# A change to a kernel

A Trainium2 kernel in raw Bass. Each change is traced through the code before it is run; then its result is given, and at the end why.

## The inputs

The reference program's inputs, by name, type and shape:

~~~text
x: float32 [4, 256, 256]
ctx_1024: float32 [4, 256, 128]
g_xattn: float32 [1]
g_ffn: float32 [1]
L0_xattn_in_proj_w: float32 [256, 128]
L0_xattn_conv_w: float32 [256, 4]
L0_xattn_conv_b: float32 [256]
L0_xattn_x_proj_w: float32 [40, 256]
L0_xattn_dt_proj_w: float32 [256, 8]
L0_xattn_dt_proj_b: float32 [256]
L0_xattn_A_log: float32 [256, 16]
L0_xattn_D: float32 [256]
L0_ffn_gate_w: float32 [256, 8]
L0_ffn_gate_b: float32 [8]
L0_ffn_expert_w: float32 [8, 256, 256]
L0_ffn_expert_b: float32 [8, 256]
~~~

## The kernel

This version passes the check below. Parts that the changes do not touch are left out, as marked.

~~~python
from contextlib import ExitStack
import concourse.bass as bass
from concourse import mybir
F32 = mybir.dt.float32
BF16 = mybir.dt.bfloat16
U32 = mybir.dt.uint32
ALU = mybir.AluOpType
ACT = mybir.ActivationFunctionType
P = 128
NB = 4
L = 256
DC = 4
DI = 256
DM = 128
NS = 16
DR = 8
NE = 8
H = DI // P
STRIP = 32
NJ = P // STRIP
GC = P // NS
NK = STRIP // GC
SB = H * NK
STEPS = NB * SB
NT = L // P
XD = DR + 2 * P
BANK = 512
JB = BANK // L
NU = NJ // JB
PARTS = 3
EPS = 1e-5
RESET = 1.0e30
A_LEAST = 1e-27
PAIR = 2
UNITS = NT * NE
WORK = 2
PE_AHEAD = 2
ACT_AHEAD = 2
DA_RING = 4
DU_RING = 3
RING = 7
DIRECT = 2
SUM_LAG = 2
COLS = {}
_at = 0
for _name, _n in (("conv_w", H * DC), ("conv_b", H), ("dt_b", H), ("a_log", H * NK * NJ), ("d", H), ("g", 2),
                  ("gate_b", NE), ("gate_w", 2 * NE), ("iota", NE), ("power", NB * H)):
    COLS[_name] = slice(_at, _at + _n)
    _at += _n
NCOLS = _at
FIRST = (("dt_lo", 0), ("b_rep", 0), ("dt0", 0), ("dt1", 0), ("c_rep", 0), ("dt_lo", 1), ("b_rep", 1))
PREPARE = (("dt_lo", -26), ("b_rep", -25), ("c_rep", -24), ("dt0", -22), ("dt1", -22), ("soft", -20), ("delta", -19),
           ("high", -18), ("rest", -17), ("mid", -12), ("low", -9))
PREPARE_1 = (("c_rep", 0), ("dt0", 0), ("dt1", 0), ("soft", 0), ("delta", 3), ("high", 4), ("rest", 5), ("mid", 7),
             ("low", 8))
Z_AT = (("z_exp", 6), ("z", 13))
FINISH = (("gate", 3), ("yt", 4), ("residual", 4), ("normalize", 6), ("xt", 7), ("logits", 9), ("choose", 9))
UNITS_FROM = 10
UNITS_IN = 13
FINISH_LAG = 4
AHEAD = (("yt", 3), ("residual", 1), ("normalize", 2), ("xt", 0), ("logits", 1), ("choose", 1))
def bank_of(b, unit):
    return NU * SB * (b + 1) + UNITS_FROM + unit * UNITS_IN // UNITS
def summed_late(b, tile):
    return bank_of(b, tile * NE + NE - 1) + FINISH_LAG >= NU * STEPS
def extra(b, unit):
    tile, e = divmod(unit, NE)
    late = summed_late(b, tile)
    return {NE // 2 - 1: [("fold_late" if late else "fold", b, tile)],
            NE - 1: [("combine" if late else "sum", b, tile)]}.get(e, [])
def schedule():
    banks = NU * SB
    last = NB * banks
    at = [[] for _ in range(last + 1)]
    for b in range(NB):
        for name, bank in Z_AT:
            at[banks * b + bank].append((name, b))
    for b in range(1, NB):
        for name, bank in PREPARE_1 if b == 1 else PREPARE:
            at[(0 if b == 1 else banks * b) + bank].append((name, b))
    left = []
    for b in range(NB - 1):
        for name, bank in FINISH:
            at[banks * (b + 1) + bank].append((name, b))
        for unit in range(UNITS):
            here = [("expert", b, unit)] + extra(b, unit)
            bank = bank_of(b, unit)
            if bank < last:
                at[bank] += here
            else:
                left += here
        for tile in range(NT):
            if not summed_late(b, tile):
                at[bank_of(b, tile * NE + NE - 1) + FINISH_LAG].append(("finish", b, tile))
    b = NB - 1
    tail = at[last]
    tail.append(("gate", b))
    for name, ahead in AHEAD:
        tail += left[:ahead] + [(name, b)]
        left = left[ahead:]
    tail += left
    for unit in range(UNITS):
        tail += [("expert", b, unit)] + extra(b, unit)
    return at
SCHEDULE = schedule()
def flamingo_block(nc, ctxt, inpt, xpt, dtwt, vecs, ident_in, pick_in, gather_in, direct_in, x_in, ew_in, eb_in, out):
    es = ExitStack()
    with es:
        def sb(name, shape, dt=F32):
            return es.enter_context(nc.sbuf_tensor(name, shape, dt))
        def pb(name, shape):
            return es.enter_context(nc.psum_tensor(name, shape, F32))
        def sem(name):
            return es.enter_context(nc.semaphore(name))
        turn = nc.dram_tensor("turn", (NB, PARTS, 2, H, P, L), BF16).ap()
        ctx = sb("ctx", [P, NB * L])
        w_in = sb("w_in", [P, DI])
        w_xp = sb("w_xp", [P, H, XD])
        w_dt = sb("w_dt", [DR, DI])
        vec = sb("vec", [P, NCOLS])
        ident = sb("ident", [P, P])
        spread = sb("spread", [PARTS * STRIP, NK, P], BF16)
        gather = sb("gather", [P, NK, STRIP])
        direct = sb("direct", [P, DIRECT, NJ, P])
        xs = sb("xs", [P, NB, H, L])
# ... lines 126 to 133 left out
        stats = sb("stats", [P, NB * H, 6])
# ... lines 135 to 140 left out
        eb_rest = sb("eb_rest", [P, NE * DI // P])
        eb_rows = sb("eb_rows", [P, NE * DI], BF16)
        ones = sb("ones", [P, P], BF16)
        conv = sb("conv", [P, H, NB * L])
        u = sb("u", [P, NB, H, L])
        dt_lo = sb("dt_lo", [DR, 2, L])
        b_rep = sb("b_rep", [P, 3, L])
        c_rep = sb("c_rep", [P, 3, L])
# ... lines 149 to 157 left out
        stack = sb("stack", [PARTS * STRIP, 2, 2, H * NJ, L], BF16)
        da = sb("da", [P, DA_RING, BANK])
        state = sb("state", [P, RING, NJ * L])
        yz = ctx[:, 0:H * L].rearrange("p (h l) -> p h l", h=H)
        skip = sb("skip", [P, H, P])
        x1 = sb("x1", [P, NB, NT, DI])
        stats2 = sb("stats2", [P, NB, NT, 6])
# ... lines 165 to 171 left out
        logits = sb("logits", [P, NT, NE])
# ... lines 173 to 179 left out
        delta_ps = pb("delta_ps", [P, 2, BANK])
        du_ps = pb("du_ps", [P, DU_RING, BANK])
        y_ps = pb("y_ps", [P, H, L])
        work = pb("work", [P, WORK, BANK])
        ld_ctx = [sem(f"ld_ctx{q}") for q in range(NB // PAIR)]
        ld_w, ld_xp, ld_vec, ld_sel, ld_x = sem("ld_w"), sem("ld_xp"), sem("ld_vec"), sem("ld_sel"), sem("ld_x")
        ld_direct = sem("ld_direct")
        ld_eb, ld_ew, eb_moved = sem("ld_eb"), sem("ld_ew"), sem("eb_moved")
        turned_out = [sem(f"turned_out{part}") for part in range(PARTS)]
        turned_in = [sem(f"turned_in{n}") for n in range(H + NB - 1)]
        stored = sem("stored")
        ones_made, eb_split, eb_cleared = sem("ones_made"), sem("eb_split"), sem("eb_cleared")
        z_vars, z_rstd, z_bias = sem("z_vars"), sem("z_rstd"), sem("z_bias")
        z_normed, z_exped, z_lned = sem("z_normed"), sem("z_exped"), sem("z_lned")
        z_sigmoid, z_gated = sem("z_sigmoid"), sem("z_gated")
        tanh_done, a_exped, a_made = sem("tanh_done"), sem("a_exped"), sem("a_made")
        in_ready, tap_done, conv_done = sem("in_ready"), sem("tap_done"), sem("conv_done")
        u_done = sem("u_done")
        sp_abs_done, sp_exped, sp_lned = sem("sp_abs_done"), sem("sp_exped"), sem("sp_lned")
        vals_done, high_done, rest_done, mid_done, low_done = (
            sem("vals_done"), sem("high_done"), sem("rest_done"), sem("mid_done"), sem("low_done"))
        work_ready = sem("work_ready")
# ... lines 202 to 204 left out
        scanned, scaled, summed = sem("scanned"), sem("scaled"), sem("summed")
# ... lines 206 to 208 left out
        masks_done, res_done = sem("masks_done"), sem("res_done")
        sum_step, experts_summed = sem("sum_step"), sem("experts_summed")
        dve_step, skip_made = sem("dve_step"), sem("skip_made")
        def in_bank(q, h):
            return (delta_ps[:, 0, :], delta_ps[:, 1, :], du_ps[:, 0, :], du_ps[:, 1, :])[q * H + h]
        def v(name, i=None):
            s = vec[:, COLS[name]]
            return s if i is None else s[:, i:i + 1]
# ... lines 217 to 219 left out
        def enlist(*item):
            order[item] = len(order)
        for task in all_tasks:
            kind, b = task[0], task[1]
            if kind in ("dt_lo", "b_rep", "c_rep", "dt0", "dt1"):
                enlist(kind, b)
            elif kind == "yt":
                for t in range(NT):
                    enlist("yt", b, t)
            elif kind == "xt":
# ... lines 230 to 235 left out
        def open_slot(pe, *item):
            k = order[item]
            if k >= WORK:
                pe.wait_ge(work_free[k % WORK], k // WORK)
            return work[:, k % WORK, 0:L]
        def await_slot(eng, *item):
            eng.wait_ge(work_ready, order[item] + 1)
            return work[:, order[item] % WORK, 0:L]
        def await_read(eng, *item):
            k = order[item]
            eng.wait_ge(work_free[k % WORK], k // WORK + 1)
        def free_of(*item):
            return work_free[order[item] % WORK]
        def halves_of(b):
            return [slice(h, h + 1) for h in range(H)] if b == 0 else [slice(0, H)]
        def parcels(b, n=None):
            return (0 if b == 0 else H + b - 1) + (len(halves_of(b)) if n is None else n + 1)
        def relu_of(b, t, first, end):
            return relus[:, (b * NT + t) % 2, first * DI:end * DI]
        block = es.enter_context(nc.Block())
        @block.sync
        def _(sp):
            sp.dma_start(w_in[:], inpt).then_inc(ld_w, 16)
            for q in range(NB // PAIR):
                cols = slice(q * PAIR * L, (q + 1) * PAIR * L)
                sp.dma_start(ctx[:, cols], ctxt[:, cols]).then_inc(ld_ctx[q], 16)
            sp.dma_start(w_xp[:], xpt).then_inc(ld_xp, 16)
            sp.dma_start(w_dt[:], dtwt).then_inc(ld_xp, 16)
            sp.dma_start(spread[:], pick_in).then_inc(ld_sel, 16)
            sp.dma_start(gather[:], gather_in).then_inc(ld_sel, 16)
            sp.dma_start(direct[:], direct_in).then_inc(ld_direct, 16)
            sp.dma_start(ident[:], ident_in).then_inc(ld_sel, 16)
            def turn_parts(b):
                if b >= 2:
                    sp.wait_ge(delta_ready, NU * SB * (b - 1))
                    sp.wait_ge(du_ready, NU * SB * (b - 1))
                for n, hs in enumerate(halves_of(b)):
                    for part, done in enumerate((high_done, mid_done, low_done)):
                        sp.wait_ge(done, parcels(b, n))
                        sp.dma_start(turn[b, part, :, hs].rearrange("v h p l -> p v h l"),
                                     parts[:, b % 2, part, :, hs]).then_inc(turned_out[part], 16)
                        if part:
                            gather_part(b, n, hs, part - 1)
                    gather_part(b, n, hs, PARTS - 1)
            def gather_part(b, n, hs, part):
                sp.wait_ge(turned_out[part], 16 * parcels(b, n))
                for which in range(2):
                    source = turn[b, part, which, hs].rearrange("h (j c) l -> c (h j) l", c=STRIP)
                    groups = slice(hs.start * NJ, hs.stop * NJ)
                    sp.dma_start(stack[part * STRIP:(part + 1) * STRIP, b % 2, which, groups],
                                 source).then_inc(turned_in[parcels(b, n) - 1], 16)
            def store(b, t):
                sp.wait_ge(res_done, b * NT + t + 1)
                sp.dma_start(out[b, t * P:(t + 1) * P, :], x1[:, b, t, :]).then_inc(stored, 16)
            turn_parts(0)
            sp.dma_start(ew[:], ew_in).then_inc(ld_ew, 16)
            sp.wait_ge(eb_split, 5)
            sp.wait_ge(eb_cleared, 1)
            for part in range(PARTS):
                sp.dma_start(eb_rows[part:part + 1, :], ebp[:, part, :]).then_inc(eb_moved, 16)
            for tasks in SCHEDULE:
                for task in tasks:
                    if task[0] == "low":
                        turn_parts(task[1])
                    if task[0] in ("combine", "finish"):
                        store(task[1], task[2])
            for arrived in turned_in:
                sp.wait_ge(arrived, 16 * PARTS * 2)
            sp.wait_ge(stored, 16 * NB * NT)
        @block.gpsimd
        def _(pool):
# ... lines 307 to 331 left out
            def low(b, n=0):
                hs = halves_of(b)[n]
                pool.wait_ge(mid_done, parcels(b, n))
                if b >= 2:
                    pool.wait_ge(turned_out[2], 16 * parcels(b - 2))
                nc.gpsimd.tensor_tensor(parts[:, b % 2, 2, :, hs], vals_rest[:, :, hs], parts[:, b % 2, 1, :, hs],
                                        ALU.subtract).then_inc(low_done, 1)
# ... lines 339 to 361 left out
            def fold(b, t):
                for e in (NE // 2 - 2, NE // 2 - 1):
                    await_read(pool, "expert", b, t * NE + e)
                nc.gpsimd.tensor_tensor(relu_of(b, t, 0, 2), relu_of(b, t, 0, 2), relu_of(b, t, 2, 4),
                                        ALU.add).then_inc(sum_step, 1)
# ... lines 367 to 383 left out
            def scale_states(i):
                b = i // SB
                pool.wait_ge(scanned, NU * (i + 1))
                c_wide = c_rep[:, b % 3, :].rearrange("p (a l) -> p a l", a=1).broadcast_to([P, NJ, L])
                strips = state[:, i % RING, :].rearrange("p (j l) -> p j l", j=NJ)
                nc.gpsimd.tensor_tensor(strips, strips, c_wide,
                                        ALU.mult).then_inc(scaled, 1)
# ... lines 391 to 402 left out
        @block.scalar
        def _(act):
            act.dma_start(vec[:], vecs).then_inc(ld_vec, 16)
            act.dma_start(xs[:], x_in.rearrange("b (h p) l -> p (b h) l", p=P)).then_inc(ld_x, 16)
            act.dma_start(eb[:], eb_in).then_inc(ld_eb, 16)
            nc.scalar.preload_act_table_set("silu_and_others")
            act.wait_ge(ld_vec, 16)
            nc.scalar.activation(tanh_g[:], v("g"), ACT.Tanh).then_inc(tanh_done, 1)
            for q in range(NB // PAIR):
                for h in range(H):
                    act.wait_ge(in_ready, H * q + h + 1)
                    nc.scalar.activation(conv[:, h, q * PAIR * L:(q + 1) * PAIR * L], in_bank(q, h), ACT.Identity,
                                         bias=v("conv_b", h), scale=v("conv_w", h * DC + DC - 1)).then_inc(tap_done, 1)
            def exp_delta(m):
                act.wait_ge(delta_ready, m + 1)
                if m >= DA_RING:
                    act.wait_ge(scanned, m - DA_RING + 1)
                for j in range(JB):
                    at = m % (NU * SB) * JB + j
                    cols = slice(j * L, (j + 1) * L)
                    ins = nc.scalar.activation(da[:, m % DA_RING, cols], delta_ps[:, m % 2, cols], ACT.Exp,
                                               scale=a_neg[:, at:at + 1])
                ins.then_inc(da_ready, 1)
            def activate_u(b):
                act.wait_ge(conv_done, H * (b // PAIR + 1))
                nc.scalar.activation(u[:, b], conv[:, :, b * L:(b + 1) * L], ACT.Silu).then_inc(u_done, 1)
            def exp_z(b):
                act.wait_ge(z_bias, 1)
                if b:
                    act.wait_ge(z_gated, b)
                if b >= 2:
                    act.wait_ge(yz_done, b - 1)
                for h in range(H):
                    t = b * H + h
                    ins = nc.scalar.activation(z_norm[:, h, :], xs[:, b, h, :], ACT.Identity, scale=rstd[:, t:t + 1],
                                               bias=neg_mean_rstd[:, t:t + 1])
                ins.then_inc(z_normed, 1)
                act.wait_ge(z_normed, b + 1)
                nc.scalar.activation(gate_z[:, b % 2], z_norm[:], ACT.Exp, scale=-1.0).then_inc(z_exped, 1)
                act.wait_ge(z_exped, b + 1)
                nc.scalar.activation(gate_z[:, b % 2], gate_z[:, b % 2], ACT.Ln, bias=1.0).then_inc(z_lned, 1)
                act.wait_ge(z_lned, b + 1)
                nc.scalar.activation(gate_z[:, b % 2], gate_z[:, b % 2], ACT.Exp, scale=-1.0).then_inc(z_sigmoid, 1)
            def copy_dt_lo(b):
                ps = await_slot(act, "dt_lo", b)
                nc.scalar.activation(dt_lo[:, b % 2, :], ps[0:DR, :], ACT.Copy).then_inc(free_of("dt_lo", b), 1)
            def copy_rep(name, rep, b):
                if b >= 3:
                    act.wait_ge(dbu_done, NU * SB * (b - 2))
                    act.wait_ge(scaled, SB * (b - 2))
                ps = await_slot(act, name, b)
                nc.scalar.activation(rep[:, b % 3, :], ps, ACT.Copy).then_inc(free_of(name, b), 1)
            def soften(h, b):
                ps = await_slot(act, f"dt{h}", b)
                if b:
                    act.wait_ge(vals_done, parcels(b - 1))
                nc.scalar.activation(sp_abs[:, h, :], ps, ACT.Abs, bias=v("dt_b", h)).then_inc(sp_abs_done, 1)
                nc.scalar.activation(sp_relu[:, h, :], ps, ACT.Relu, bias=v("dt_b", h)).then_inc(
                    free_of(f"dt{h}", b), 1)
            def soft(b):
                for n, hs in enumerate(halves_of(b)):
                    soften_exp(b, n, hs)
            def soften_exp(b, n, hs):
                act.wait_ge(sp_abs_done, H * b + hs.stop)
                nc.scalar.activation(sp_exp[:, hs], sp_abs[:, hs], ACT.Exp, scale=-1.0).then_inc(sp_exped, 1)
                act.wait_ge(sp_exped, parcels(b, n))
                nc.scalar.activation(sp_ln[:, hs], sp_exp[:, hs], ACT.Ln, bias=1.0).then_inc(sp_lned, 1)
            def high(b, n=0):
                hs = halves_of(b)[n]
                act.wait_ge(vals_done, parcels(b, n))
                if b >= 2:
                    act.wait_ge(turned_out[0], 16 * parcels(b - 2))
                nc.scalar.activation(parts[:, b % 2, 0, :, hs], vals[:, :, hs], ACT.Copy).then_inc(high_done, 1)
            def mid(b, n=0):
                hs = halves_of(b)[n]
                act.wait_ge(rest_done, parcels(b, n))
                if b >= 2:
                    act.wait_ge(turned_out[1], 16 * parcels(b - 2))
                nc.scalar.activation(parts[:, b % 2, 1, :, hs], vals_rest[:, :, hs], ACT.Copy).then_inc(mid_done, 1)
            def normalize(b):
                act.wait_ge(x1_bias, b + 1)
                for t in range(NT):
                    if b:
                        await_read(act, "xt", b - 1, t)
                    nc.scalar.activation(xn[:, t, :], x1[:, b, t, :], ACT.Identity, scale=rstd2[:, b, t:t + 1],
                                         bias=bias2[:, b, t:t + 1]).then_inc(xn_done, 1)
            def copy_xnt(b):
                for t in range(NT):
                    ps = await_slot(act, "xt", b, t)
                    nc.scalar.activation(xnt[:, b, t], ps.rearrange("p (k c) -> p k c", k=2), ACT.Copy).then_inc(
                        free_of("xt", b, t), 1)
# ... lines 494 to 499 left out
                ps = await_slot(act, "expert", b, unit)
                nc.scalar.activation(relus[:, tile % 2, e * DI:(e + 1) * DI], ps, ACT.Relu,
                                     scale=mask[:, b, unit // NE, e:e + 1]).then_inc(free_of("expert", b, unit), 1)
            run = {"z_exp": exp_z, "dt_lo": copy_dt_lo,
                   "b_rep": lambda b: copy_rep("b_rep", b_rep, b), "c_rep": lambda b: copy_rep("c_rep", c_rep, b),
                   "dt0": lambda b: soften(0, b), "dt1": lambda b: soften(1, b), "soft": soft, "high": high,
                   "mid": mid, "normalize": normalize, "xt": copy_xnt, "expert": expert}
            activate_u(0)
            activate_u(1)
            run["dt_lo"](0)
            run["b_rep"](0)
            act.wait_ge(ld_sel, 48)
            for h in range(H):
                nc.scalar.activation(skip[:, h, :], ident[:], ACT.Copy, scale=v("d", h)).then_inc(skip_made, 1)
            activate_u(2)
            activate_u(3)
            nc.scalar.preload_act_table_set("natural_log_exp_and_others")
            nc.scalar.activation(a_exp[:], v("a_log"), ACT.Exp).then_inc(a_exped, 1)
            for n, hs in enumerate(halves_of(0)):
                run[f"dt{n}"](0)
                soften_exp(0, n, hs)
            for name in ("c_rep",):
                run[name](0)
            act.wait_ge(a_made, 1)
            high(0, 0)
            run["dt_lo"](1)
            mid(0, 0)
            high(0, 1)
            exp_delta(0)
            run["b_rep"](1)
            mid(0, 1)
            for m in range(1, ACT_AHEAD):
                exp_delta(m)
            for i in range(STEPS):
                for n in range(NU):
                    if NU * i + n + ACT_AHEAD < NU * STEPS:
# ... lines 536 to 543 left out
        def _(dve):
            steps = [0]
            def link(ins):
                steps[0] += 1
                ins.then_inc(dve_step, 1)
                dve.wait_ge(dve_step, steps[0])
            def convolve(q):
                cols = slice(q * PAIR * L, (q + 1) * PAIR * L)
                step_of = [0] * H
                for lag in range(1, DC):
                    for h in range(H):
                        ps = in_bank(q, h).rearrange("p (b l) -> p b l", b=PAIR)
                        acc = conv[:, h, cols].rearrange("p (b l) -> p b l", b=PAIR)
                        if lag == 1:
                            dve.wait_ge(tap_done, H * q + h + 1)
                        else:
                            dve.wait_ge(dve_step, step_of[h])
                        ins = nc.vector.scalar_tensor_tensor(
                            out=acc[:, :, lag:], in0=ps[:, :, :L - lag], scalar=v("conv_w", h * DC + DC - 1 - lag),
                            in1=acc[:, :, lag:], op0=ALU.mult, op1=ALU.add)
                        if lag < DC - 1:
                            steps[0] += 1
                            step_of[h] = steps[0]
                            ins.then_inc(dve_step, 1)
                        else:
                            ins.then_inc(conv_done, 1)
            def gate_of_z(b):
                dve.wait_ge(z_sigmoid, b + 1)
                nc.vector.tensor_tensor(gate_z[:, b % 2], z_norm[:], gate_z[:, b % 2], ALU.mult).then_inc(z_gated, 1)
            def delta(b):
                for n, hs in enumerate(halves_of(b)):
                    dve.wait_ge(sp_exped, parcels(b, n))
                    link(nc.vector.tensor_scalar(sp_rest[:, hs], sp_exp[:, hs], 1.0, -1.0, ALU.add, ALU.add))
                    link(nc.vector.tensor_tensor(sp_fix[:, hs], sp_exp[:, hs], sp_rest[:, hs], ALU.subtract))
                    dve.wait_ge(sp_lned, parcels(b, n))
                    link(nc.vector.tensor_tensor(sp_rest[:, hs], sp_ln[:, hs], sp_fix[:, hs], ALU.add))
                    if b:
                        dve.wait_ge(rest_done, parcels(b - 1))
                    if b == 1:
                        dve.wait_ge(delta_ready, NU * DIRECT)
                    link(nc.vector.tensor_tensor(vals[:, 0, hs], sp_relu[:, hs], sp_rest[:, hs], ALU.add))
                    dve.wait_ge(u_done, b + 1)
                    link(nc.vector.tensor_tensor(vals[:, 1, hs], vals[:, 0, hs], u[:, b, hs], ALU.mult))
                    nc.vector.memset(vals[:, 0, hs, 0:1], RESET).then_inc(vals_done, 1)
            def make_dbu(m):
                b = m // (NU * SB)
                dve.wait_ge(du_ready, m + 1)
                if m % (NU * SB) == 0:
                    await_read(dve, "b_rep", b)
                b_wide = b_rep[:, b % 3, :].rearrange("p (a l) -> p a l", a=1).broadcast_to([P, JB, L])
                bank = du_ps[:, m % DU_RING, :].rearrange("p (j l) -> p j l", j=JB)
                nc.vector.tensor_tensor(bank, bank, b_wide, ALU.mult).then_inc(dbu_done, 1)
# ... lines 596 to 604 left out
            def gate(b):
                dve.wait_ge(summed, (b + 1) * SB)
                dve.wait_ge(z_gated, b + 1)
                nc.vector.tensor_tensor(yz[:], y_ps[:], gate_z[:, b % 2], ALU.mult).then_inc(yz_done, 1)
# ... lines 609 to 633 left out
            def fold_late(b, t):
                for e in (NE // 2 - 2, NE // 2 - 1):
                    await_read(dve, "expert", b, t * NE + e)
                link(nc.vector.tensor_tensor(relu_of(b, t, 0, 2), relu_of(b, t, 0, 2), relu_of(b, t, 2, 4), ALU.add))
            def finish(b, t):
                dve.wait_ge(experts_summed, b * NT + t + 1)
                nc.vector.scalar_tensor_tensor(out=x1[:, b, t, :], in0=relu_of(b, t, 0, 1),
                                               scalar=half_tanh[:, 0:1], in1=x1[:, b, t, :], op0=ALU.mult,
                                               op1=ALU.add).then_inc(res_done, 1)
            def combine(b, t):
                def relu(first, end):
                    return relu_of(b, t, first, end)
                def onto_x1(e):
                    return nc.vector.scalar_tensor_tensor(out=x1[:, b, t, :], in0=relu(e, e + 1),
                                                          scalar=half_tanh[:, 0:1], in1=x1[:, b, t, :],
                                                          op0=ALU.mult, op1=ALU.add)
# ... lines 650 to 655 left out
                link(onto_x1(0))
                await_read(dve, "expert", b, t * NE + NE - 1)
                onto_x1(NE - 1).then_inc(res_done, 1)
            run = {"z": gate_of_z, "delta": delta, "gate": gate, "residual": residual,
                   "choose": choose, "fold_late": fold_late, "finish": finish, "combine": combine}
            convolve(0)
            convolve(1)
            dve.wait_ge(ld_x, 16)
            for t in range(NB * H):
                last = nc.vector.bn_stats(stats[:, t, :], xs[:, t // H, t % H, :])
            link(last)
            for t in range(NB * H):
                last = nc.vector.bn_aggr(moments[:, t, :], stats[:, t, :])
            link(last)
# ... lines 670 to 672 left out
            nc.vector.tensor_scalar(a_neg[:], a_exp[:], A_LEAST, -1.0, ALU.max, ALU.mult).then_inc(a_made, 1)
            dve.wait_ge(tanh_done, 1)
            link(nc.vector.tensor_scalar(half_tanh[:], tanh_g[:, 1:2], 0.5, None, ALU.mult))
            delta(0)
            make_dbu(0)
            for i in range(STEPS):
                for n in range(NU):
                    if NU * i + n + 1 < NU * STEPS:
                        make_dbu(NU * i + n + 1)
# ... lines 682 to 694 left out
                    run[task[0]](*task[1:])
        @block.tensor
        def _(pe):
            pe.wait_ge(ld_w, 16)
            for q in range(NB // PAIR):
                pe.wait_ge(ld_ctx[q], 16)
                for h in range(H):
                    nc.tensor.matmul(in_bank(q, h), w_in[:, h * P:(h + 1) * P],
                                     ctx[:, q * PAIR * L:(q + 1) * PAIR * L], start=True,
                                     stop=True).then_inc(in_ready, 1)
            def project_u(name, cols, b):
                pe.wait_ge(u_done, b + 1)
                ps = open_slot(pe, name, b)
                for h in range(H):
                    ins = nc.tensor.matmul(ps[0:cols.stop - cols.start, :], w_xp[:, h, cols], u[:, b, h, :],
                                           start=(h == 0), stop=(h == H - 1))
                ins.then_inc(work_ready, 1)
            def project_dt(h, b):
                await_read(pe, "dt_lo", b)
                ps = open_slot(pe, f"dt{h}", b)
                nc.tensor.matmul(ps, w_dt[:, h * P:(h + 1) * P], dt_lo[:, b % 2, :], start=True,
                                 stop=True).then_inc(work_ready, 1)
# ... lines 717 to 728 left out
            def spread_unit(m):
                b = m // (NU * SB)
                if m == 0:
                    pe.wait_ge(ld_direct, 16)
                    pe.wait_ge(conv_done, H * NB // PAIR)
                    pe.wait_ge(vals_done, 1)
                if m == NU * DIRECT:
                    pe.wait_ge(ld_sel, 48)
# ... lines 737 to 796 left out
            run = {"dt_lo": lambda b: project_u("dt_lo", slice(0, DR), b),
                   "b_rep": lambda b: project_u("b_rep", slice(DR, DR + P), b),
                   "c_rep": lambda b: project_u("c_rep", slice(DR + P, DR + 2 * P), b),
                   "dt0": lambda b: project_dt(0, b), "dt1": lambda b: project_dt(1, b),
                   "yt": turn_y, "xt": turn_xn, "logits": choose, "expert": expert}
            pe.wait_ge(ld_xp, 32)
            for name, b in FIRST:
                run[name](b)
# ... lines 805 to 820 left out
def kernel(x, ctx_1024, g_xattn, g_ffn, L0_xattn_in_proj_w, L0_xattn_conv_w, L0_xattn_conv_b, L0_xattn_x_proj_w,
# ... lines 822 to 827 left out
    def halves(a):
        a = np.asarray(a).reshape(H, P, -1)
        return a.transpose(1, 0, 2).reshape(P, -1)
    def rows(a):
        return np.broadcast_to(np.asarray(a).reshape(1, -1), (P, np.asarray(a).size))
    a_log = np.asarray(L0_xattn_A_log).reshape(H, NJ, NK, GC, NS).transpose(3, 4, 0, 2, 1).reshape(P, H * NK * NJ)
    vecs = np.concatenate([
        halves(L0_xattn_conv_w), halves(L0_xattn_conv_b), halves(L0_xattn_dt_proj_b), a_log, halves(L0_xattn_D),
        rows(g_xattn), rows(g_ffn), rows(L0_ffn_gate_b), halves(L0_ffn_gate_w),
        rows(np.arange(NE, dtype=np.float32)), rows(np.full(NB * H, -0.5, np.float32))], axis=1)
    choice = np.zeros((STRIP, NK, GC, NS), np.float32)
# ... lines 839 to 843 left out
    xp = np.concatenate([xp[:DR], np.tile(xp[DR:DR + NS], (GC, 1)), np.tile(xp[DR + NS:], (GC, 1))], axis=0)
    arrays = {
        "ctxt": np.asarray(ctx_1024).transpose(2, 0, 1).reshape(DM, NB * L),
        "inpt": np.asarray(L0_xattn_in_proj_w).T,
        "xpt": xp.T.reshape(H, P, XD).transpose(1, 0, 2),
        "dtwt": np.asarray(L0_xattn_dt_proj_w).T,
        "vecs": vecs,
        "ident_in": np.eye(P, dtype=np.float32),
        "pick_in": np.tile(choice, (PARTS, 1, 1)).astype(ml_dtypes.bfloat16),
# ... lines 853 to 861 left out
    aps = {k: nc.dram_tensor(k, a.shape, mybir.dt.from_np(a.dtype), kind="ExternalInput").ap()
           for k, a in arrays.items()}
    out = nc.dram_tensor("out", (NB, L, DI), F32, kind="ExternalOutput").ap()
# ... lines 865 to 867 left out
~~~

## The check

Each version is built for the chip and then run in the instruction-level simulator with its race detector on. The run must end, and the outputs must be finite and agree with the reference within bounds. A version can fail by a data race, a semaphore race, a deadlock, NaN or inf, wrong values, a read of memory that it has not written, or a refusal by the build. The simulator fills memory that was never written with NaN and refuses most reads of bytes that still belong to an earlier tile.

## Change 1, to the kernel above

~~~diff
--- before.py
+++ after.py
@@ -39,20 +39,22 @@
 DA_RING = 4
 DU_RING = 3
 RING = 7
-DIRECT = 2
+DIRECT = 3
 SUM_LAG = 2
+WARM = 34
 COLS = {}
 _at = 0
-for _name, _n in (("conv_w", H * DC), ("conv_b", H), ("dt_b", H), ("a_log", H * NK * NJ), ("d", H), ("g", 2),
+for _name, _n in (("conv_b", H), ("dt_b", H), ("a_log", H * NK * NJ), ("d", H), ("g", 2),
                   ("gate_b", NE), ("gate_w", 2 * NE), ("iota", NE), ("power", NB * H)):
     COLS[_name] = slice(_at, _at + _n)
     _at += _n
 NCOLS = _at
-FIRST = (("dt_lo", 0), ("b_rep", 0), ("dt0", 0), ("dt1", 0), ("c_rep", 0), ("dt_lo", 1), ("b_rep", 1))
-PREPARE = (("dt_lo", -26), ("b_rep", -25), ("c_rep", -24), ("dt0", -22), ("dt1", -22), ("soft", -20), ("delta", -19),
-           ("high", -18), ("rest", -17), ("mid", -12), ("low", -9))
-PREPARE_1 = (("c_rep", 0), ("dt0", 0), ("dt1", 0), ("soft", 0), ("delta", 3), ("high", 4), ("rest", 5), ("mid", 7),
-             ("low", 8))
+FIRST = (("dt_lo", 0), ("dt0", 0), ("dt1", 0), ("b_rep", 0))
+PREPARE = (("dt_lo", -20), ("b_rep", -19), ("c_rep", -18), ("dt0", -18), ("dt1", -18), ("soft", -16), ("delta", -15),
+           ("high", -14), ("rest", -13), ("mid", -10), ("low", -8))
+PREPARE_1 = (("dt_lo", 3), ("b_rep", 3), ("c_rep", 4), ("dt0", 4), ("dt1", 4), ("soft", 5), ("delta", 6), ("high", 7),
+             ("rest", 7), ("mid", 9), ("low", 9))
+INPUT = {1: ((0, 0), 1, 2), 2: ((6, 7), 8, 9), 3: ((10, 11), 12, 13)}
 Z_AT = (("z_exp", 6), ("z", 13))
 FINISH = (("gate", 3), ("yt", 4), ("residual", 4), ("normalize", 6), ("xt", 7), ("logits", 9), ("choose", 9))
 UNITS_FROM = 10
@@ -75,6 +77,12 @@
     for b in range(NB):
         for name, bank in Z_AT:
             at[banks * b + bank].append((name, b))
+    at[0].append(("c_rep", 0))
+    for b, (halves, sigmoid, activate) in INPUT.items():
+        for h, bank in enumerate(halves):
+            at[bank].append(("in", b, h))
+        at[sigmoid].append(("sigmoid", b))
+        at[activate].append(("u", b))
     for b in range(1, NB):
         for name, bank in PREPARE_1 if b == 1 else PREPARE:
             at[(0 if b == 1 else banks * b) + bank].append((name, b))
@@ -103,7 +111,7 @@
         tail += [("expert", b, unit)] + extra(b, unit)
     return at
 SCHEDULE = schedule()
-def flamingo_block(nc, ctxt, inpt, xpt, dtwt, vecs, ident_in, pick_in, gather_in, direct_in, x_in, ew_in, eb_in, out):
+def flamingo_block(nc, ctxt, inpt, xpt, dtwt, vecs, ident_in, pick_in, gather_in, direct_in, x_in, ew_in, eb_in, taps_in, out):
     es = ExitStack()
     with es:
         def sb(name, shape, dt=F32):
@@ -115,6 +123,8 @@
         turn = nc.dram_tensor("turn", (NB, PARTS, 2, H, P, L), BF16).ap()
         ctx = sb("ctx", [P, NB * L])
         w_in = sb("w_in", [P, DI])
+        taps = sb("taps", [P, DC, DI])
+        w_tap = sb("w_tap", [P, DC, DI])
         w_xp = sb("w_xp", [P, H, XD])
         w_dt = sb("w_dt", [DR, DI])
         vec = sb("vec", [P, NCOLS])
@@ -141,7 +151,8 @@
         eb_rest = sb("eb_rest", [P, NE * DI // P])
         eb_rows = sb("eb_rows", [P, NE * DI], BF16)
         ones = sb("ones", [P, P], BF16)
-        conv = sb("conv", [P, H, NB * L])
+        minus_cb = sb("minus_cb", [P, H])
+        sig = sb("sig", [P, H, L])
         u = sb("u", [P, NB, H, L])
         dt_lo = sb("dt_lo", [DR, 2, L])
         b_rep = sb("b_rep", [P, 3, L])
@@ -158,7 +169,7 @@
         stack = sb("stack", [PARTS * STRIP, 2, 2, H * NJ, L], BF16)
         da = sb("da", [P, DA_RING, BANK])
         state = sb("state", [P, RING, NJ * L])
-        yz = ctx[:, 0:H * L].rearrange("p (h l) -> p h l", h=H)
+        yz = sb("yz", [P, H, L])
         skip = sb("skip", [P, H, P])
         x1 = sb("x1", [P, NB, NT, DI])
         stats2 = sb("stats2", [P, NB, NT, 6])
@@ -181,8 +192,9 @@
         du_ps = pb("du_ps", [P, DU_RING, BANK])
         y_ps = pb("y_ps", [P, H, L])
         work = pb("work", [P, WORK, BANK])
-        ld_ctx = [sem(f"ld_ctx{q}") for q in range(NB // PAIR)]
-        ld_w, ld_xp, ld_vec, ld_sel, ld_x = sem("ld_w"), sem("ld_xp"), sem("ld_vec"), sem("ld_sel"), sem("ld_x")
+        ld_ctx = [sem(f"ld_ctx{q}") for q in range(2)]
+        ld_taps = [sem(f"ld_taps{tap}") for tap in range(DC)]
+        ld_w, ld_xp, ld_vec, ld_sel, ld_x = sem("ld_w"), sem("ld_xp"), sem("ld_vec"), sem("ld_sel"), [sem(f"ld_x{q}") for q in range(2)]
         ld_direct = sem("ld_direct")
         ld_eb, ld_ew, eb_moved = sem("ld_eb"), sem("ld_ew"), sem("eb_moved")
         turned_out = [sem(f"turned_out{part}") for part in range(PARTS)]
@@ -193,8 +205,8 @@
         z_normed, z_exped, z_lned = sem("z_normed"), sem("z_exped"), sem("z_lned")
         z_sigmoid, z_gated = sem("z_sigmoid"), sem("z_gated")
         tanh_done, a_exped, a_made = sem("tanh_done"), sem("a_exped"), sem("a_made")
-        in_ready, tap_done, conv_done = sem("in_ready"), sem("tap_done"), sem("conv_done")
-        u_done = sem("u_done")
+        tap_scaled, in_ready, u_first, u_done = sem("tap_scaled"), sem("in_ready"), sem("u_first"), sem("u_done")
+        cb_made, sig_exped, sig_lned, sig_done = sem("cb_made"), sem("sig_exped"), sem("sig_lned"), sem("sig_done")
         sp_abs_done, sp_exped, sp_lned = sem("sp_abs_done"), sem("sp_exped"), sem("sp_lned")
         vals_done, high_done, rest_done, mid_done, low_done = (
             sem("vals_done"), sem("high_done"), sem("rest_done"), sem("mid_done"), sem("low_done"))
@@ -209,8 +221,11 @@
         masks_done, res_done = sem("masks_done"), sem("res_done")
         sum_step, experts_summed = sem("sum_step"), sem("experts_summed")
         dve_step, skip_made = sem("dve_step"), sem("skip_made")
-        def in_bank(q, h):
-            return (delta_ps[:, 0, :], delta_ps[:, 1, :], du_ps[:, 0, :], du_ps[:, 1, :])[q * H + h]
+        def await_u(eng, b):
+            if b:
+                eng.wait_ge(u_done, H * b)
+            else:
+                eng.wait_ge(u_first, H)
         def v(name, i=None):
             s = vec[:, COLS[name]]
             return s if i is None else s[:, i:i + 1]
@@ -223,6 +238,8 @@
             kind, b = task[0], task[1]
             if kind in ("dt_lo", "b_rep", "c_rep", "dt0", "dt1"):
                 enlist(kind, b)
+            elif kind == "in":
+                enlist(*task)
             elif kind == "yt":
                 for t in range(NT):
                     enlist("yt", b, t)
@@ -256,14 +273,16 @@
         @block.sync
         def _(sp):
             sp.dma_start(w_in[:], inpt).then_inc(ld_w, 16)
-            for q in range(NB // PAIR):
-                cols = slice(q * PAIR * L, (q + 1) * PAIR * L)
-                sp.dma_start(ctx[:, cols], ctxt[:, cols]).then_inc(ld_ctx[q], 16)
+            for tap in reversed(range(DC)):
+                sp.dma_start(taps[:, tap, :], taps_in[tap:tap + 1, :].broadcast_to([P, DI])).then_inc(ld_taps[tap], 16)
+                if tap == DC - 1:
+                    sp.dma_start(ctx[:, 0:L], ctxt[:, 0:L]).then_inc(ld_ctx[0], 16)
             sp.dma_start(w_xp[:], xpt).then_inc(ld_xp, 16)
             sp.dma_start(w_dt[:], dtwt).then_inc(ld_xp, 16)
+            sp.dma_start(direct[:], direct_in).then_inc(ld_direct, 16)
+            sp.dma_start(ctx[:, L:], ctxt[:, L:]).then_inc(ld_ctx[1], 16)
             sp.dma_start(spread[:], pick_in).then_inc(ld_sel, 16)
             sp.dma_start(gather[:], gather_in).then_inc(ld_sel, 16)
-            sp.dma_start(direct[:], direct_in).then_inc(ld_direct, 16)
             sp.dma_start(ident[:], ident_in).then_inc(ld_sel, 16)
             def turn_parts(b):
                 if b >= 2:
@@ -403,16 +422,13 @@
         @block.scalar
         def _(act):
             act.dma_start(vec[:], vecs).then_inc(ld_vec, 16)
-            act.dma_start(xs[:], x_in.rearrange("b (h p) l -> p (b h) l", p=P)).then_inc(ld_x, 16)
+            for q in range(2):
+                pair = slice(q * PAIR, (q + 1) * PAIR)
+                act.dma_start(xs[:, pair], x_in[pair].rearrange("b (h p) l -> p (b h) l", p=P)).then_inc(ld_x[q], 16)
             act.dma_start(eb[:], eb_in).then_inc(ld_eb, 16)
             nc.scalar.preload_act_table_set("silu_and_others")
             act.wait_ge(ld_vec, 16)
             nc.scalar.activation(tanh_g[:], v("g"), ACT.Tanh).then_inc(tanh_done, 1)
-            for q in range(NB // PAIR):
-                for h in range(H):
-                    act.wait_ge(in_ready, H * q + h + 1)
-                    nc.scalar.activation(conv[:, h, q * PAIR * L:(q + 1) * PAIR * L], in_bank(q, h), ACT.Identity,
-                                         bias=v("conv_b", h), scale=v("conv_w", h * DC + DC - 1)).then_inc(tap_done, 1)
             def exp_delta(m):
                 act.wait_ge(delta_ready, m + 1)
                 if m >= DA_RING:
@@ -423,9 +439,24 @@
                     ins = nc.scalar.activation(da[:, m % DA_RING, cols], delta_ps[:, m % 2, cols], ACT.Exp,
                                                scale=a_neg[:, at:at + 1])
                 ins.then_inc(da_ready, 1)
-            def activate_u(b):
-                act.wait_ge(conv_done, H * (b // PAIR + 1))
-                nc.scalar.activation(u[:, b], conv[:, :, b * L:(b + 1) * L], ACT.Silu).then_inc(u_done, 1)
+            def first_u():
+                for h in range(H):
+                    act.wait_ge(in_ready, h + 1)
+                    nc.scalar.activation(u[:, 0, h, :], du_ps[:, h, 0:L], ACT.Silu, bias=v("conv_b", h)).then_inc(
+                        u_first, 1)
+            def exp_in(b, h):
+                ps = await_slot(act, "in", b, h)
+                if h == 0 and b == 1:
+                    act.wait_ge(cb_made, 1)
+                if h == 0 and b > 1:
+                    act.wait_ge(u_done, H * (b - 1))
+                nc.scalar.activation(sig[:, h, :], ps, ACT.Exp, bias=minus_cb[:, h:h + 1], scale=-1.0).then_inc(
+                    sig_exped, 1)
+            def sigmoid(b):
+                act.wait_ge(sig_exped, H * b)
+                nc.scalar.activation(sig[:], sig[:], ACT.Ln, bias=1.0).then_inc(sig_lned, 1)
+                act.wait_ge(sig_lned, b)
+                nc.scalar.activation(sig[:], sig[:], ACT.Exp, scale=-1.0).then_inc(sig_done, 1)
             def exp_z(b):
                 act.wait_ge(z_bias, 1)
                 if b:
@@ -500,36 +531,27 @@
                 ps = await_slot(act, "expert", b, unit)
                 nc.scalar.activation(relus[:, tile % 2, e * DI:(e + 1) * DI], ps, ACT.Relu,
                                      scale=mask[:, b, unit // NE, e:e + 1]).then_inc(free_of("expert", b, unit), 1)
-            run = {"z_exp": exp_z, "dt_lo": copy_dt_lo,
+            run = {"z_exp": exp_z, "in": exp_in, "sigmoid": sigmoid, "dt_lo": copy_dt_lo,
                    "b_rep": lambda b: copy_rep("b_rep", b_rep, b), "c_rep": lambda b: copy_rep("c_rep", c_rep, b),
                    "dt0": lambda b: soften(0, b), "dt1": lambda b: soften(1, b), "soft": soft, "high": high,
                    "mid": mid, "normalize": normalize, "xt": copy_xnt, "expert": expert}
-            activate_u(0)
-            activate_u(1)
-            run["dt_lo"](0)
-            run["b_rep"](0)
-            act.wait_ge(ld_sel, 48)
-            for h in range(H):
-                nc.scalar.activation(skip[:, h, :], ident[:], ACT.Copy, scale=v("d", h)).then_inc(skip_made, 1)
-            activate_u(2)
-            activate_u(3)
+            first_u()
             nc.scalar.preload_act_table_set("natural_log_exp_and_others")
             nc.scalar.activation(a_exp[:], v("a_log"), ACT.Exp).then_inc(a_exped, 1)
             for n, hs in enumerate(halves_of(0)):
                 run[f"dt{n}"](0)
                 soften_exp(0, n, hs)
-            for name in ("c_rep",):
-                run[name](0)
+            run["b_rep"](0)
             act.wait_ge(a_made, 1)
+            exp_delta(0)
             high(0, 0)
-            run["dt_lo"](1)
+            exp_delta(1)
             mid(0, 0)
             high(0, 1)
-            exp_delta(0)
-            run["b_rep"](1)
             mid(0, 1)
-            for m in range(1, ACT_AHEAD):
-                exp_delta(m)
+            act.wait_ge(ld_sel, 48)
+            for h in range(H):
+                nc.scalar.activation(skip[:, h, :], ident[:], ACT.Copy, scale=v("d", h)).then_inc(skip_made, 1)
             for i in range(STEPS):
                 for n in range(NU):
                     if NU * i + n + ACT_AHEAD < NU * STEPS:
@@ -547,31 +569,17 @@
                 steps[0] += 1
                 ins.then_inc(dve_step, 1)
                 dve.wait_ge(dve_step, steps[0])
-            def convolve(q):
-                cols = slice(q * PAIR * L, (q + 1) * PAIR * L)
-                step_of = [0] * H
-                for lag in range(1, DC):
-                    for h in range(H):
-                        ps = in_bank(q, h).rearrange("p (b l) -> p b l", b=PAIR)
-                        acc = conv[:, h, cols].rearrange("p (b l) -> p b l", b=PAIR)
-                        if lag == 1:
-                            dve.wait_ge(tap_done, H * q + h + 1)
-                        else:
-                            dve.wait_ge(dve_step, step_of[h])
-                        ins = nc.vector.scalar_tensor_tensor(
-                            out=acc[:, :, lag:], in0=ps[:, :, :L - lag], scalar=v("conv_w", h * DC + DC - 1 - lag),
-                            in1=acc[:, :, lag:], op0=ALU.mult, op1=ALU.add)
-                        if lag < DC - 1:
-                            steps[0] += 1
-                            step_of[h] = steps[0]
-                            ins.then_inc(dve_step, 1)
-                        else:
-                            ins.then_inc(conv_done, 1)
+            def activate_u(b):
+                dve.wait_ge(sig_done, b)
+                for h in range(H):
+                    ps = await_slot(dve, "in", b, h)
+                    nc.vector.scalar_tensor_tensor(out=u[:, b, h, :], in0=ps, scalar=v("conv_b", h), in1=sig[:, h, :],
+                                                   op0=ALU.add, op1=ALU.mult).then_inc(u_done, 1)
             def gate_of_z(b):
                 dve.wait_ge(z_sigmoid, b + 1)
                 nc.vector.tensor_tensor(gate_z[:, b % 2], z_norm[:], gate_z[:, b % 2], ALU.mult).then_inc(z_gated, 1)
-            def delta(b):
-                for n, hs in enumerate(halves_of(b)):
+            def delta(b, parts_of_b=None):
+                for n, hs in enumerate(halves_of(b)) if parts_of_b is None else parts_of_b:
                     dve.wait_ge(sp_exped, parcels(b, n))
                     link(nc.vector.tensor_scalar(sp_rest[:, hs], sp_exp[:, hs], 1.0, -1.0, ALU.add, ALU.add))
                     link(nc.vector.tensor_tensor(sp_fix[:, hs], sp_exp[:, hs], sp_rest[:, hs], ALU.subtract))
@@ -582,7 +590,7 @@
                     if b == 1:
                         dve.wait_ge(delta_ready, NU * DIRECT)
                     link(nc.vector.tensor_tensor(vals[:, 0, hs], sp_relu[:, hs], sp_rest[:, hs], ALU.add))
-                    dve.wait_ge(u_done, b + 1)
+                    await_u(dve, b)
                     link(nc.vector.tensor_tensor(vals[:, 1, hs], vals[:, 0, hs], u[:, b, hs], ALU.mult))
                     nc.vector.memset(vals[:, 0, hs, 0:1], RESET).then_inc(vals_done, 1)
             def make_dbu(m):
@@ -656,14 +664,23 @@
                 link(onto_x1(0))
                 await_read(dve, "expert", b, t * NE + NE - 1)
                 onto_x1(NE - 1).then_inc(res_done, 1)
-            run = {"z": gate_of_z, "delta": delta, "gate": gate, "residual": residual,
+            run = {"z": gate_of_z, "u": activate_u, "delta": delta, "gate": gate, "residual": residual,
                    "choose": choose, "fold_late": fold_late, "finish": finish, "combine": combine}
-            convolve(0)
-            convolve(1)
-            dve.wait_ge(ld_x, 16)
-            for t in range(NB * H):
-                last = nc.vector.bn_stats(stats[:, t, :], xs[:, t // H, t % H, :])
-            link(last)
+            dve.wait_ge(ld_w, 16)
+            for tap in reversed(range(DC)):
+                dve.wait_ge(ld_taps[tap], 16)
+                nc.vector.tensor_tensor(w_tap[:, tap, :], w_in[:], taps[:, tap, :], ALU.mult).then_inc(tap_scaled, 1)
+            dve.wait_ge(ld_vec, 16)
+            nc.vector.tensor_scalar(minus_cb[:], v("conv_b"), -1.0, None, ALU.mult).then_inc(cb_made, 1)
+            def stats_of_x(q):
+                dve.wait_ge(ld_x[q], 16)
+                for t in range(q * PAIR * H, (q + 1) * PAIR * H):
+                    ins = nc.vector.bn_stats(stats[:, t, :], xs[:, t // H, t % H, :])
+                return ins
+            stats_of_x(0)
+            ps = await_slot(dve, "dt_lo", 0)
+            nc.vector.tensor_copy(dt_lo[:, 0, :], ps[0:DR, :]).then_inc(free_of("dt_lo", 0), 1)
+            link(stats_of_x(1))
             for t in range(NB * H):
                 last = nc.vector.bn_aggr(moments[:, t, :], stats[:, t, :])
             link(last)
@@ -673,8 +690,10 @@
             nc.vector.tensor_scalar(a_neg[:], a_exp[:], A_LEAST, -1.0, ALU.max, ALU.mult).then_inc(a_made, 1)
             dve.wait_ge(tanh_done, 1)
             link(nc.vector.tensor_scalar(half_tanh[:], tanh_g[:, 1:2], 0.5, None, ALU.mult))
-            delta(0)
+            first = list(enumerate(halves_of(0)))
+            delta(0, first[:1])
             make_dbu(0)
+            delta(0, first[1:])
             for i in range(STEPS):
                 for n in range(NU):
                     if NU * i + n + 1 < NU * STEPS:
@@ -695,15 +714,26 @@
                     run[task[0]](*task[1:])
         @block.tensor
         def _(pe):
-            pe.wait_ge(ld_w, 16)
-            for q in range(NB // PAIR):
-                pe.wait_ge(ld_ctx[q], 16)
-                for h in range(H):
-                    nc.tensor.matmul(in_bank(q, h), w_in[:, h * P:(h + 1) * P],
-                                     ctx[:, q * PAIR * L:(q + 1) * PAIR * L], start=True,
-                                     stop=True).then_inc(in_ready, 1)
+            pe.wait_ge(ones_made, 1)
+            for n in range(WARM):
+                nc.tensor.matmul(delta_ps[:, 0, 0:P], ones[:], ones[:], start=True, stop=True)
+            def convolve(ps, b, h):
+                for lag in range(DC):
+                    if b == 0 and h == 0:
+                        pe.wait_ge(tap_scaled, lag + 1)
+                    ins = nc.tensor.matmul(ps[:, lag:L], w_tap[:, DC - 1 - lag, h * P:(h + 1) * P],
+                                           ctx[:, b * L:(b + 1) * L - lag], start=(lag == 0), stop=(lag == DC - 1))
+                return ins
+            pe.wait_ge(ld_ctx[0], 16)
+            for h in range(H):
+                convolve(du_ps[:, h, 0:L], 0, h).then_inc(in_ready, 1)
+            def project_in(b, h):
+                if b == 1 and h == 0:
+                    pe.wait_ge(ld_ctx[1], 16)
+                ps = open_slot(pe, "in", b, h)
+                convolve(ps, b, h).then_inc(work_ready, 1)
             def project_u(name, cols, b):
-                pe.wait_ge(u_done, b + 1)
+                await_u(pe, b)
                 ps = open_slot(pe, name, b)
                 for h in range(H):
                     ins = nc.tensor.matmul(ps[0:cols.stop - cols.start, :], w_xp[:, h, cols], u[:, b, h, :],
@@ -730,7 +760,7 @@
                 b = m // (NU * SB)
                 if m == 0:
                     pe.wait_ge(ld_direct, 16)
-                    pe.wait_ge(conv_done, H * NB // PAIR)
+                    pe.wait_ge(u_first, H)
                     pe.wait_ge(vals_done, 1)
                 if m == NU * DIRECT:
                     pe.wait_ge(ld_sel, 48)
@@ -798,7 +828,7 @@
                    "b_rep": lambda b: project_u("b_rep", slice(DR, DR + P), b),
                    "c_rep": lambda b: project_u("c_rep", slice(DR + P, DR + 2 * P), b),
                    "dt0": lambda b: project_dt(0, b), "dt1": lambda b: project_dt(1, b),
-                   "yt": turn_y, "xt": turn_xn, "logits": choose, "expert": expert}
+                   "in": project_in, "yt": turn_y, "xt": turn_xn, "logits": choose, "expert": expert}
             pe.wait_ge(ld_xp, 32)
             for name, b in FIRST:
                 run[name](b)
@@ -832,7 +862,7 @@
         return np.broadcast_to(np.asarray(a).reshape(1, -1), (P, np.asarray(a).size))
     a_log = np.asarray(L0_xattn_A_log).reshape(H, NJ, NK, GC, NS).transpose(3, 4, 0, 2, 1).reshape(P, H * NK * NJ)
     vecs = np.concatenate([
-        halves(L0_xattn_conv_w), halves(L0_xattn_conv_b), halves(L0_xattn_dt_proj_b), a_log, halves(L0_xattn_D),
+        halves(L0_xattn_conv_b), halves(L0_xattn_dt_proj_b), a_log, halves(L0_xattn_D),
         rows(g_xattn), rows(g_ffn), rows(L0_ffn_gate_b), halves(L0_ffn_gate_w),
         rows(np.arange(NE, dtype=np.float32)), rows(np.full(NB * H, -0.5, np.float32))], axis=1)
     choice = np.zeros((STRIP, NK, GC, NS), np.float32)
@@ -845,6 +875,7 @@
     arrays = {
         "ctxt": np.asarray(ctx_1024).transpose(2, 0, 1).reshape(DM, NB * L),
         "inpt": np.asarray(L0_xattn_in_proj_w).T,
+        "taps_in": np.asarray(L0_xattn_conv_w).reshape(DI, DC).T,
         "xpt": xp.T.reshape(H, P, XD).transpose(1, 0, 2),
         "dtwt": np.asarray(L0_xattn_dt_proj_w).T,
         "vecs": vecs,
~~~

### Trace

1. The hunks, in order.
- Constants: `DIRECT` 2 to 3, `WARM = 34`, `conv_w` dropped from `COLS`, new `FIRST`, `PREPARE`, `PREPARE_1` and `INPUT`.
- `schedule`: `c_rep` 0 and then `in` 1 enter bank 0; `in`, `sigmoid` and `u` tasks are added for b = 1..3.
- Buffers: `taps`, `w_tap`, `minus_cb`, `sig` and a separate `yz` are added; `conv` is removed.
- Semaphores: `ld_ctx` and `ld_x` in two parts, four `ld_taps`, plus `tap_scaled`, `u_first`, `cb_made`, `sig_exped`, `sig_lned`, `sig_done`; `tap_done` and `conv_done` go.
- `await_u` replaces `in_bank`; `in` is enlisted in `order`, so it takes `work` slots.
- Sync queue: tap loads, split `ctx`, earlier `direct`.
- Scalar: `first_u`, `exp_in`, `sigmoid`, a new prologue order.
- Vector: tap scaling, `minus_cb`, `activate_u`, the copy of `dt_lo` 0, split statistics, `delta` in two parts.
- Tensor: warm matmuls, convolution by four accumulated matmuls, `project_in`.
- Host: `taps_in` of shape [4, 256], `conv_w` out of `vecs`.

2. Is the tap order right? The vector loop scales taps 3, 2, 1, 0, and each adds 1 to `tap_scaled`. Lag 0 waits for 1 and uses `w_tap[:, 3]`; lag 3 waits for 4 and uses `w_tap[:, 0]`. The removed code used `DC - 1 - lag` as well. Half h=1 follows those waits on the same queue. `w_in` reaches the tensor engine through the vector engine's wait on `ld_w`. This closes.

3. Is the accumulation legal? Lag 0 writes columns 0:256 with `start=True`; lag 3 writes 3:256 from `ctx[:, b*256 : b*256+253]`. All later columns lie in those lag 0 wrote. The Trainium skill's PSUM page says the first matmul clears the bank's bits and sets them on the columns written, so later lags add. For b=0 the halves use `du_ps` banks 0 and 1. A `work` slot is its own 2 KiB bank, so no second group is open in it. Correct.

4. Do the warm matmuls disturb anything? They write `delta_ps[:, 0, 0:128]` from `ones` after `ones_made`. No later reader wants these values; `spread_unit(0)` comes on the same tensor queue, whose matmuls complete in program order by the skill's tensor engine page. The increment of `ones_made` is in left-out lines, and the semaphore already existed.

5. Is `u` ordered? For b=0, `first_u` gives `u_first` = 2, and `await_u` waits for 2. For b=1, `activate_u` adds 2 to `u_done` and the wait is `H * 1` = 2; for b=3 it is 6. `spread_unit(0)` waits `u_first` 2 before overwriting the `du_ps` banks that the scalar engine read. These waits close it.

6. Are the new vector operands sound? `activate_u` has one PSUM input, one SBUF input and a scalar in `vec`, all at partition 0. `ld_vec` is waited on before `minus_cb`. `sig` is read after `sig_done` b, and `exp_in` for the next b waits `u_done` H*(b-1) before rewriting it. In `sigmoid`, Exp, Ln and Exp are linked by `sig_exped` and `sig_lned`. No fault there.

7. Slot numbers, from `FIRST` and then bank 0, as the printed task lists give them (the line that joins them into `all_tasks` is left out):
- k=0 `dt_lo` 0, slot 0
- k=1 `dt0` 0, slot 1
- k=2 `dt1` 0, slot 0
- k=3 `b_rep` 0, slot 1
- k=4 `c_rep` 0, slot 0
- k=5 `in` 1,0, slot 1
- k=6 `in` 1,1, slot 0
- k=7 `dt_lo` 1, slot 1
- k=8 `b_rep` 1, slot 0

8. First trips. The vector copy of `dt_lo` 0 brings `work_free[0]` to 1. `dt0` needs that read and then slot 1, which is fresh. `dt1` opens on `work_free[0]` >= 1; its Relu makes that 2. `b_rep` opens on `work_free[1]` >= 1, from `dt0`'s Relu, and its copy makes that 2. `c_rep` opens on `work_free[0]` >= 2, and its copy makes it 3. `in` 1,0 opens on `work_free[1]` >= 2 and `in` 1,1 on `work_free[0]` >= 3. All these are met.

9. Who releases k=5 and k=6? The readers of an `in` slot are `exp_in` and `activate_u`. `exp_in` ends in `.then_inc(sig_exped, 1)`. `activate_u` ends in `.then_inc(u_done, 1)`. Neither names `free_of("in", b, h)`, and every printed body of another slot consumer has one increment of `free_of(...)` per item. `open_slot` is unchanged: `pe.wait_ge(work_free[k % WORK], k // WORK)`.

10. At bank 3, `project_u("dt_lo", ..., 1)` passes `await_u` with `u_done` = 2, then `open_slot` for k=7 waits `work_free[1] >= 3`. Slot 1 has had releases from k=1 and k=3 only, so it stands at 2. Could a later item lift it? Each later release follows a matmul queued behind this wait on the same tensor queue. The knowledge from `u_done` that the slot was read does not change the counter. If the left-out joining line shifted the numbers, two enlisted items with no release would still leave a slot short. Without this projection the scalar engine's `copy_dt_lo(1)` waits on `work_ready` 8 for ever, and the stall spreads.

11. Prologue order: can it stall earlier? `exp_delta(0)` needs `vals_done` 1 through the tensor engine. The vector engine gives that in `delta(0, first[:1])` before `make_dbu(0)`, whose `await_read` of `b_rep` 0 is met by the scalar copy ahead of `exp_delta(0)`. `skip` waits `ld_sel` 48, all issued before `turn_parts(0)`. No earlier stall is seen.

12. `c_rep` 0 has moved from before `exp_delta(0)` to a bank 0 task, after `exp_delta(1)`. `scale_states(0)` waits only `scanned` 2, which by the printed lines needs `da_ready` for units 0 and 1. Does anything order the scalar copy before the GpSimd read? Step 11 does not. `scan` and the GpSimd loop are left out, so a race here is likely but stays possible rather than shown.

13. `DIRECT = 3` sizes `direct`, and `delta(1)` waits `NU * 3` = 6. The host array and `spread_into` are left out. SBUF growth is small (6 KiB or so after `conv` goes), and the total cannot be formed.

14. Weighing: the missing release of the `in` slots stops the tensor engine at k=7 on every schedule. The unordered `c_rep` 0 read would be met sooner, but rests on lines not printed. The forecast is that the run hangs on `work_free[1] >= 3`, with a race on `c_rep` as the alternative.

Verdict before the run: it deadlocks (chance of passing: 3 in 100).

### Result

The version failed with a data race.

~~~text
RaceCondition: Single-core race (core 0)
READ(c_rep) without proper synchronization with prior op WRITE(c_rep) which is Activation instruction #30, but this READ is only synchronized with Activation instructions through #25.
Prior Instruction I-454 : ACT Activation wait:S[work_ready]>=5 out=[dt.float32@c_rep_set:[[768, 128], [1, 256]]] in=[dt.float32@work_set:[[1024, 128], [1, 256]], 0, 1, 0] func=ActivationFunctionType.Copy  update:S[work_free0]++1
Current Instruction I-200 :  PL TensorTensor wait:S[scanned]>=2 out=[dt.float32@state_set:[[7168, 128], [1, 1024]]] in=[dt.float32@state_set:[[7168, 128], [1, 1024]], dt.float32@c_rep_set:[[768, 128], [0, 4], [1, 256]]] op=AluOpType.mult  update:S[scaled]++1
~~~

## Trying a fix

Step 12: WRITE(c_rep), Activation #30, I-454, precedes READ I-200, whose `scanned` >= 2 reaches only #25. `scale_states` needs `await_read` on `c_rep`, like `make_dbu` on `b_rep`. Steps 9 and 10 found the missing `in` releases: `activate_u` must raise `work_free`, replacing `u_done` at its printed waits.

~~~diff
--- before.py
+++ after.py
@@ -206,5 +206,5 @@
         z_sigmoid, z_gated = sem("z_sigmoid"), sem("z_gated")
         tanh_done, a_exped, a_made = sem("tanh_done"), sem("a_exped"), sem("a_made")
-        tap_scaled, in_ready, u_first, u_done = sem("tap_scaled"), sem("in_ready"), sem("u_first"), sem("u_done")
+        tap_scaled, in_ready, u_first = sem("tap_scaled"), sem("in_ready"), sem("u_first")
         cb_made, sig_exped, sig_lned, sig_done = sem("cb_made"), sem("sig_exped"), sem("sig_lned"), sem("sig_done")
         sp_abs_done, sp_exped, sp_lned = sem("sp_abs_done"), sem("sp_exped"), sem("sp_lned")
@@ -224,5 +224,6 @@
         def await_u(eng, b):
             if b:
-                eng.wait_ge(u_done, H * b)
+                for h in range(H):
+                    await_read(eng, "in", b, h)
             else:
                 eng.wait_ge(u_first, H)
@@ -404,4 +405,6 @@
                 b = i // SB
                 pool.wait_ge(scanned, NU * (i + 1))
+                if i % SB == 0:
+                    await_read(pool, "c_rep", b)
                 c_wide = c_rep[:, b % 3, :].rearrange("p (a l) -> p a l", a=1).broadcast_to([P, NJ, L])
                 strips = state[:, i % RING, :].rearrange("p (j l) -> p j l", j=NJ)
@@ -450,5 +453,5 @@
                     act.wait_ge(cb_made, 1)
                 if h == 0 and b > 1:
-                    act.wait_ge(u_done, H * (b - 1))
+                    await_u(act, b - 1)
                 nc.scalar.activation(sig[:, h, :], ps, ACT.Exp, bias=minus_cb[:, h:h + 1], scale=-1.0).then_inc(
                     sig_exped, 1)
@@ -575,5 +578,6 @@
                     ps = await_slot(dve, "in", b, h)
                     nc.vector.scalar_tensor_tensor(out=u[:, b, h, :], in0=ps, scalar=v("conv_b", h), in1=sig[:, h, :],
-                                                   op0=ALU.add, op1=ALU.mult).then_inc(u_done, 1)
+                                                   op0=ALU.add, op1=ALU.mult).then_inc(
+                        free_of("in", b, h), 1)
             def gate_of_z(b):
                 dve.wait_ge(z_sigmoid, b + 1)
~~~

The pool now waits for `work_free[0]` >= 3, which includes the `c_rep` 0 copy. Each `in` slot is released by its last reader, so `work_free[1]` reaches 3 for `dt_lo` 1. The main risk is bank 12: `dt_lo` 2 waits there for `activate_u(3)` from bank 13, which ends only if the left-out tensor loop likely spreads unit 14 before its tasks. A left-out use of `u_done` would also fail. Both seem unlikely. Chance of passing: 76 in 100.

The patched version passed the check.

The pass confirms the two repairs together: no race on `c_rep`, and a run that ends. The try credits #25 to `scanned` >= 2, but the message says only that the read is synchronized through #25. Counted over the printed scalar queue with its four DMAs and without the table preloads, `exp_delta(1)` ends at #22 and #25 is `mid(0, 1)`, which the pool likely reaches through the `mid_done` wait in `low`. The patched version was not run on a chip. The patch cures the fault and gives up no part of the change. No run tested the `in` releases alone. For b >= 1 the added wait is likely surplus, since `scanned` probably covers those copies. The bank 12 worry and the absence of other `u_done` uses rested on left-out lines; the run met neither a stall nor a leftover use.

## Why change 1 failed

A reader on another engine must wait, directly or through a chain, on an increment that is ordered after its producer's work, be it the producer's own or that of later work on its queue; a count raised by the producer's queue before it says nothing of later work there. Before the change the copy of `c_rep` 0 stood ahead of `exp_delta(0)`, and likely the chain `da_ready`, `scanned` ordered it; `scan` is not printed.

A chip would be exposed too (not run): the Trainium skill's architecture overview says engines run independently and that unsynchronised access to the same memory is a real hazard. GpSimd could multiply by bytes not yet written.

The trace in hindsight. Step 14 went wrong. Step 12 had found the exact pair, yet left it "possible rather than shown", and step 14 put the hang above it although it granted that the race "would be met sooner".

Step 12 also said that `scanned` 2 needs `da_ready` "by the printed lines", but no printed line waits on `da_ready`; that was an inference about `scan`. The body of `scale_states` is printed whole and has one wait, `scanned`; the printed prologue puts both `exp_delta` calls ahead of the loop in which `c_rep` 0 now runs. The checker objects to a missing order, whatever the timing, and step 0 of the scan comes before the bank 3 projection.

The hang of steps 9 and 10 recounts correctly: k=7 needs `work_free[1]` >= 3, while only k=1 and k=3 release slot 1. No run shows it, since the race stopped the first run and the patched version mends both.

To carry over. When a producer is moved later on its queue, list every reader on other engines and check that each one's wait covers the new position; a wait on other work that once came after the producer no longer covers it if that work now comes first. Such a missing order met early outranks a hang met several banks later.
